# A change to a kernel

A Trainium2 kernel in raw Bass. Each change is traced through the code before it is run; then its result is given, and at the end why.

## The inputs

From the reference program:

~~~python
kernel_name = 'mk_cond_seq_d2_seqx_r8_a44a9b'
~~~

The reference program's inputs, by name, type and shape:

~~~text
x: float32 [16, 128, 128]
cond_1024: float32 [16, 128]
mask_BxS_bk1: bool [16, 128]
L0_cond_norm1_w: float32 [128]
L0_cond_film1_w: float32 [128, 256]
L0_cond_film1_b: float32 [256]
L0_cond_q_w: float32 [128, 128]
L0_cond_q_b: float32 [128]
L0_cond_k_w: float32 [128, 128]
L0_cond_k_b: float32 [128]
L0_cond_v_w: float32 [128, 128]
L0_cond_v_b: float32 [128]
L0_cond_proj_w: float32 [128, 128]
L0_cond_proj_b: float32 [128]
L0_cond_norm2_w: float32 [128]
L0_cond_film2_w: float32 [128, 256]
L0_cond_film2_b: float32 [256]
L0_cond_mlp_w1: float32 [128, 512]
L0_cond_mlp_b1: float32 [512]
L0_cond_mlp_w2: float32 [512, 128]
L0_cond_mlp_b2: float32 [128]
L1_cond_qkv_w: float32 [384, 128]
L1_cond_qkv_b: float32 [384]
L1_cond_proj_w: float32 [128, 128]
L1_cond_proj_b: float32 [128]
L1_cond_fc1_w: float32 [512, 128]
L1_cond_fc1_b: float32 [512]
L1_cond_fc2_w: float32 [128, 512]
L1_cond_fc2_b: float32 [128]
L1_cond_ada_w: float32 [768, 128]
L1_cond_ada_b: float32 [768]
~~~

## The kernel

This version passes the check below. Parts that the changes do not touch are left out, as marked.

~~~python
from contextlib import ExitStack
import concourse.bass as bass
from concourse import mybir
F32 = mybir.dt.float32
F32R = mybir.dt.float32r
BF16 = mybir.dt.bfloat16
I32 = mybir.dt.int32
ALU = mybir.AluOpType
ACT = mybir.ActivationFunctionType
AX = mybir.AxisListType
B, N, C = 16, 128, 128
H, HD = 16, 8
F = 4 * C
FC = F // C
G = 4
# ... lines 16 to 18 left out
MROW = 12
# ... lines 20 to 33 left out
def build(nc, x, weights, rows, mask, mask_t, gates, out):
    with ExitStack() as ctx:
        def sb(name, shape, dt=F32):
            return ctx.enter_context(nc.sbuf_tensor(name, shape, dt))
        def sem(name):
            return ctx.enter_context(nc.semaphore(name))
        W = sb("W", [128, W_ALL])
        R = sb("R", [128, R_ALL])
        xs = sb("xs", [N, B, C])
        xb = sb("xb", [N, B, C])
# ... lines 44 to 52 left out
        ident = sb("ident", [128, 128])
        identb = sb("identb", [128, 128], BF16)
        xn = [sb(f"xn{u}", [N, G, C]) for u in range(2)]
# ... lines 56 to 65 stand in the diff
        arden = sb("arden", [N, 2, G])
        wvp = sb("wvp", [C, C])
# ... lines 68 to 76 left out
        gate = sb("gate", [N, B, 2, C])
        pbias1 = sb("pbias1", [N, C])
        bcol1 = sb("bcol1", [C, N])
        gtmp = sb("gtmp", [N, G, C])
        mask_i = sb("mask_i", [128, B, N], I32)
        maskt_i = sb("maskt_i", [N, B], I32)
        valid = sb("valid", [N, B])
        mod32 = sb("mod32", [128, 32])
        sel_f = sb("sel_f", [128, 4])
        row_amp = sb("row_amp", [128, 1])
# ... lines 87 to 93 stand in the diff
        qbv = [sb(f"qbv{u}", [N, C]) for u in range(2)]
        qk = [sb(f"qk{u}", [N, 2, H, HD]) for u in range(2)]
# ... lines 96 to 107 stand in the diff
        onT = [sb(f"onT{u}", [C, N]) for u in range(2)]
        attn = [sb(f"attn{u}", [N, C]) for u in range(2)]
        ps = ctx.enter_context(nc.psum_tensor("ps", [128, 8, 512], F32))
        def bank(i):
            return ps[:, i, :].rearrange("p (g n) -> p g n", g=G)
# ... lines 113 to 120 left out
        COL = {"q_b": 0, "k_b": 1, "v_b": 2, "n1": 3, "n2": 4, "film1": 5, "film2": 7, "mlp_b1": 9}
        COL1 = {"ada": 0, "v_b": 6, "fc1": 7}
# ... lines 123 to 132 stand in the diff
        PER_GROUP = 2 * G + 2
        def stats_end(k, g):
            return PER_GROUP * (G * k + g + 1)
        def settled(eng):
            eng.sem_inc(s["settled"], 1)
        def batch(t, b):
            return t[:, bass.ds(b, 1), :].rearrange("p a c -> p (a c)")
        block = ctx.enter_context(nc.Block())
        @block.sync
        def _(sp):
            sp.dma_start(xs[:, 0:G], x[:, 0:G]).then_inc(s["x_in0"], 16)
            for n, (a, b) in enumerate((("q", "x_end"), ("ada", "qkv"), ("mlp1", "m_end"), ("qkv", None))):
                a, b = W_AT[a], W_AT[b] if b else W_ALL
                sp.dma_start(W[:, a:b], weights[:, a:b]).then_inc(s[("w_attn0", "w_ada", "w_mlp0", "w_block1")[n]], 16)
                if n == 0:
                    for g in range(1, 4):
                        sp.dma_start(xs[:, G * g:G * g + G], x[:, G * g:G * g + G]).then_inc(s[f"x_in{g}"], 16)
# ... lines 150 to 152 left out
            sp.dma_start(gate[:], gates.rearrange("b f -> (b f)").partition_broadcast(128)).then_inc(s["gate_in"], 16)
# ... lines 154 to 158 left out
        def _(pe):
            mm = nc.tensor.matmul
            def transposes(dst, src, signal):
                for j in range(G):
                    ins = nc.tensor.transpose(dst[:, j], src[:, j], ident[:])
# ... lines 164 to 167 left out
            def a_qkv(g):
# ... lines 169 to 173 left out
                for j in range(G):
                    ins = mm(bank(3)[:, j], hT[u][:, j], wvp[:], start=True, stop=True, skip_group_check=True)
                ins.then_inc(s["a_V"], 1)
            def a_scores(g):
# ... lines 178 to 180 left out
                for j in range(G):
                    ins = mm(bank(4 + 3 * u)[:, j], qT[u][:, j], kT[u][:, j], start=True, stop=True, skip_group_check=True)
# ... lines 183 to 187 left out
            def a_weighted(g):
# ... lines 189 to 191 left out
                for j in range(G):
                    ins = mm(bank(6)[:, j], pT0[g % 2][:, j], v0[g % 2][:, j], start=True, stop=True, skip_group_check=True)
                ins.then_inc(s["a_PV"], 1)
            def m_norm(p, g, t_bank):
                pe.wait_ge(s[p + "xn"], g + 1)
                if g:
                    pe.wait_ge(s[p + "h"], g)
                transposes(bank(t_bank), xn[g % 2], s[p + "T"])
            def m_up(p, g, w1, h_bank, chunks=range(FC)):
                for f in chunks:
# ... lines 202 to 205 left out
                    mm(ps[:, h_bank + f, :], w(w1, C, C * f), hT[g % 2][:], start=True, stop=True).then_inc(s[p + "M1"], 1)
            def m_down(p, g, w2, o_bank):
# ... lines 208 to 210 left out
                for j in range(G):
                    for f in range(FC):
                        ins = mm(bank(o_bank)[:, j], hid[g % 2][:, f, j], w(w2, C, C * f),
                                 start=(f == 0), stop=(f == FC - 1), skip_group_check=True)
                ins.then_inc(s[p + "M2"], 1)
            def front_a(b, u):
                pe.wait_ge(s["c_xc"], b + 1)
                nc.tensor.transpose(ps[:, 6, 0:N], xc[u][:], ident[:]).then_inc(s["c_Tx"], 1)
            def front_b(b, u):
                pe.wait_ge(s["c_h"], b + 1)
                mm(ps[:, 4, 0:2 * C], hc[u][:], w("qkv", 2 * C), start=True, stop=True).then_inc(s["c_QK"], 1)
                mm(ps[:, 7, 0:C], hc[u][:], w("qkv", C, 2 * C), start=True, stop=True).then_inc(s["c_V"], 1)
            def split_rows(u, n, t):
                return qkx[u][:, n].rearrange("n (t r) s d -> n t (r s d)", t=4)[:, t]
            def front_q(b, u):
                pe.wait_ge(s["c_lo"], 2 * b + 1)
                for t in range(4):
                    ins = nc.tensor.transpose(bank(6)[:, t], split_rows(u, 0, t), ident[:])
# ... lines 229 to 274 stand in the diff
                    pe.wait_ge(s["c_v"], b + 1)
                    if not isinstance(b, int) or b:
# ... lines 277 to 286 stand in the diff
                pe.wait_ge(s["c_oT"], b + 1)
                for e in range(2):
                    ins = nc.tensor.transpose(ps[:, 5, 128 * e:128 * e + 128], oT[u][:, e], ident[:])
                ins.then_inc(s["c_T2"], 1)
            def back_b(b, u):
                pe.wait_ge(s["c_on"], b + 1)
                nc.tensor.transpose(ps[:, 4, 0:N], on[u][:].rearrange("n h d -> n (h d)"), ident[:]).then_inc(s["c_T3"], 1)
# ... lines 294 to 324 stand in the diff
                ins = mm(ps[:, 7, B * j:B * j + B], w(("film1", "film2")[j // 2], C, C * (j % 2)), w("cond", B),
                         start=(j == 0), stop=True, skip_group_check=True)
            ins.then_inc(s["film_mm"], 1)
# ... lines 328 to 330 left out
            mm(ps[:, 6, 0:C], w("vt"), w("proj"), start=True, stop=True).then_inc(s["wvp_mm"], 1)
            pe.wait_ge(s["bcol_ok"], 1)
            mm(ps[:, 5, 0:C], bcol[:], w("proj"), start=True, stop=True).then_inc(s["wvp_mm"], 1)
# ... lines 334 to 349 left out
            m_norm("b_", 1, 0)
# ... lines 351 to 353 left out
            pe.wait_ge(s["w_ada"], 16)
            pe.wait_ge(s["silu_ok"], 1)
# ... lines 356 to 361 stand in the diff
                         skip_group_check=True)
            ins.then_inc(s["gate_mm"], 1)
# ... lines 364 to 367 left out
            mm(ps[:, 6, 0:C], bcol1[:], w("proj1"), start=True, stop=True).then_inc(s["bias_mm"], 1)
            m_norm("b_", 2, 0)
            m_down("b_", 0, "mlp2", 5)
            m_up("b_", 2, "mlp1", 1)
            m_norm("b_", 3, 0)
# ... lines 373 to 377 left out
            front_a(0, 0)
            pe.wait_ge(s["b_gelu"], 4 * FC)
            front_b(0, 0)
# ... lines 381 to 395 stand in the diff
            m_norm("d_", 1, 6)
            back_a(B - 1, 1)
            m_up("d_", 0, "fc1", 0, range(2))
            back_b(B - 1, 1)
            m_up("d_", 0, "fc1", 0, range(2, 4))
            back_c(B - 1, 1)
            m_up("d_", 1, "fc1", 0)
            m_norm("d_", 2, 6)
            m_down("d_", 0, "fc2", 7)
# ... lines 405 to 411 left out
        def _(act):
            a = nc.scalar.activation
            act.dma_start(W[:, 0:W_AT["q"]], weights[:, 0:W_AT["q"]]).then_inc(s["w_film"], 16)
            act.dma_start(R[:, :], rows.partition_broadcast(128)).then_inc(s["rows_in"], 16)
            act.dma_start(mask_i[:], mask.rearrange("b n -> (b n)").partition_broadcast(128)).then_inc(s["mask_in"], 16)
            act.dma_start(maskt_i[:], mask_t).then_inc(s["mask_in"], 16)
            act.wait_ge(s["w_film"], 16)
            a(cond_e[:], w("cond", B), ACT.Exp, scale=-1.0).then_inc(s["silu_e"], 1)
            def affine(p, g, k, src):
                act.wait_ge(s[p + "T"], g + 1)
                for j in range(G):
                    b = G * g + j
                    ins = a(hT[g % 2][:, j], src[:, j], ACT.Identity, bias=shift[:, k, b:b + 1],
# ... lines 425 to 463 left out
            def front_h(b, u):
                act.wait_ge(s["c_Tx"], b + 1)
                act.wait_ge(s["ada_ok"], 1)
                a(hc[u][:], ps[:, 6, 0:N], ACT.Identity, bias=shift[:, 2, bass.ds(b, 1)],
                  scale=scale[:, 2, bass.ds(b, 1)]).then_inc(s["c_h"], 1)
            def front_v(b, u):
                act.wait_ge(s["c_V"], b + 1)
                v = ps[:, 7, 0:C].rearrange("n (a k d) -> n a k d", k=2, d=HD)
                slots = vx[u][:].rearrange("n (a z) -> n a z", z=64)
                for k in range(2):
                    ins = a(slots[:, :, 48 * k:48 * k + HD], v[:, :, k], ACT.Copy)
                ins.then_inc(s["c_v"], 1)
            def front_hi(b, u):
                for n, (ready, slots, signal) in enumerate((("c_q", slice(0, 2), "c_hiq"), ("c_k", slice(0, 4, 2), "c_hik"))):
                    act.wait_ge(s[ready], b + 1)
                    a(qkx[u][:, n, :, slots].bitcast(F32R), qk[u][:, n].unsqueeze(2).broadcast_to((N, H, 2, HD)),
                      ACT.Copy).then_inc(s[signal], 1)
# ... lines 481 to 486 stand in the diff
                    a(pT[u][:, 2 * e:2 * e + 2], ps[:, 2 * e:2 * e + 2, :].rearrange("n r (t q) -> n r t q", t=4),
                      ACT.Exp, scale=HD ** -0.5).then_inc(s["c_exp"], 1)
# ... lines 489 to 517 stand in the diff
            gelus("d_", 0, ACT.Gelu_apprx_tanh, "cols1", COL1["fc1"], 0)
            gelus("d_", 1, ACT.Gelu_apprx_tanh, "cols1", COL1["fc1"], 0)
            affine("d_", 2, 3, bank(6))
            gelus("d_", 2, ACT.Gelu_apprx_tanh, "cols1", COL1["fc1"], 0)
            affine("d_", 3, 3, bank(6))
            gelus("d_", 3, ACT.Gelu_apprx_tanh, "cols1", COL1["fc1"], 0)
        @block.vector
        def _(dve):
            v = nc.vector
            v.memset(half[:], -0.5).then_inc(s["half_ok"], 1)
            def statistics(k, g):
                ok = s["stats_ok"]
                base = stats_end(k, g) - PER_GROUP
                if base:
                    dve.wait_ge(ok, base)
                for j in range(G):
                    v.bn_stats(bn[:, j], xs[:, G * g + j]).then_inc(ok, 1)
                for j in range(G):
                    dve.wait_ge(ok, base + j + 1)
                    v.bn_aggr(agg[:, j], bn[:, j]).then_inc(ok, 1)
                ve = var_eps[:, k, G * g:G * g + G]
                dve.wait_ge(ok, base + 2 * G)
# ... lines 540 to 547 left out
            def m_norm(p, k, g):
                dve.wait_ge(s[p + "pow"], g + 1)
                if g > 1:
                    dve.wait_ge(s[p + "T"], g - 1)
                for j in range(G):
                    b = G * g + j
                    if k == 1:
                        ins = v.tensor_scalar(xn[g % 2][:, j], xs[:, b], rstd[:, 1, b:b + 1], None, ALU.mult)
                    else:
                        ins = v.tensor_scalar(xn[g % 2][:, j], xs[:, b], mean[:, 1, b:b + 1], rstd[:, 3, b:b + 1],
                                              ALU.subtract, ALU.mult)
                ins.then_inc(s[p + "xn"], 1)
# ... lines 560 to 626 left out
            def b_residual(g):
# ... lines 628 to 630 left out
                v.tensor_tensor(xs[:, b:b + G], bank(5), xb[:, b:b + G], ALU.add).then_inc(s["b_res"], 1)
                dve.wait_ge(s["b_res"], g + 1)
                statistics(2, g)
            def d_residual(g):
# ... lines 635 to 638 left out
                v.tensor_tensor(gmul[g % 2][:], bank(7), gate[:, b:b + G, 1, :], ALU.mult).then_inc(s["d_gm"], 1)
                dve.wait_ge(s["d_gm"], g + 1)
                dve.wait_ge(s["d_xb"], g + 1)
                v.tensor_tensor(xs[:, b:b + G], gmul[g % 2][:], xb[:, b:b + G], ALU.add).then_inc(s["d_res"], 1)
            dve.wait_ge(s["a_res"], 12)
            statistics(1, 2)
# ... lines 645 to 651 stand in the diff
                                      1.0 if n < 2 else 0.0, ALU.add, ALU.add)
            ins.then_inc(s["ada_ok"], 1)
            dve.wait_ge(s["gate_mm"], 1)
# ... lines 655 to 662 stand in the diff
            v.tensor_scalar(row_amp[:], mod32[:, MROW:MROW + 1], -MASKED, None, ALU.mult)
            v.tensor_scalar(row_neg[:], mod32[:, MROW:MROW + 1], MASKED, None, ALU.mult).then_inc(s["selc_ok"], 1)
            dve.wait_ge(s["bias_mm"], 1)
            v.tensor_tensor(pbias1[:], ps[:, 6, 0:C], row("proj1_b"), ALU.add).then_inc(s["pbias_ok"], 1)
            b_residual(0)
            m_norm("b_", 1, 3)
            b_residual(1)
            b_residual(2)
            def front_x(b, u):
                if not isinstance(b, int) or b >= 2:
                    dve.wait_ge(s["c_Tx"], b - 1)
                settled(dve)
                v.tensor_scalar(xc[u][:], batch(xs, b), mean[:, 0, bass.ds(b, 1)], rstd[:, 2, bass.ds(b, 1)],
                                ALU.subtract, ALU.mult).then_inc(s["c_xc"], 1)
            def front_qk(b, u):
                dve.wait_ge(s["c_QK"], b + 1)
                dve.wait_ge(s["c_qbv"], b + 1)
                settled(dve)
                v.scalar_tensor_tensor(out=qk[u][:, 0].rearrange("n h d -> n (h d)"), in0=ps[:, 4, 0:C],
                                       scalar=valid[:, bass.ds(b, 1)], in1=qbv[u][:], op0=ALU.mult, op1=ALU.add)\
                    .then_inc(s["c_q"], 1)
                v.tensor_tensor(qk[u][:, 1].rearrange("n h d -> n (h d)"), ps[:, 4, C:2 * C], row("qk_b", C, C), ALU.add)\
                    .then_inc(s["c_k"], 1)
# ... lines 686 to 699 stand in the diff
                dve.wait_ge(s["c_nm"], 4 * b + 1)
                settled(dve)
                v.scalar_tensor_tensor(out=rest, in0=m, scalar=valid[:, bass.ds(b, 1)], in1=nm[u][:, :, 0:4],
                                       op0=ALU.mult, op1=ALU.subtract).then_inc(s["c_nm"], 1)
                dve.wait_ge(s["c_nm"], 4 * b + 2)
                v.tensor_copy(nm[u][:, :, 4:8], rest).then_inc(s["c_nm"], 1)
                dve.wait_ge(s["c_nm"], 4 * b + 3)
# ... lines 707 to 713 stand in the diff
                v.reciprocal(rden[u][:], o[:, :, HD]).then_inc(s["c_rden"], 1)
                dve.wait_ge(s["c_rden"], b + 1)
                v.tensor_tensor(on[u][:], o[:, :, 0:HD], rden[u][:].unsqueeze(2).broadcast_to((N, 16, HD)), ALU.mult)\
                    .then_inc(s["c_on"], 1)
            def turned_o(b, u):
                dve.wait_ge(s["c_T3"], b + 1)
                v.tensor_copy(onT[u][:], ps[:, 4, 0:N]).then_inc(s["c_onT"], 1)
            def gated(b, u):
                dve.wait_ge(s["c_pr"], b + 1)
                dve.wait_ge(s["gate_in"], 16)
                settled(dve)
                v.tensor_tensor(attn[u][:], ps[:, 5, 0:C], gate[:, bass.ds(b, 1), 0, :].rearrange("p a c -> p (a c)"),
                                ALU.mult).then_inc(s["c_at"], 1)
            def next_statistics(b):
                dve.wait_ge(s["c_res"], b + 1)
                settled(dve)
                v.bn_stats(bn_c[:], batch(xs, b)).then_inc(s["c_st"], 1)
                dve.wait_ge(s["c_st"], 4 * b + 1)
                settled(dve)
                v.bn_aggr(agg_c[:], bn_c[:]).then_inc(s["c_st"], 1)
                dve.wait_ge(s["c_st"], 4 * b + 2)
# ... lines 735 to 774 stand in the diff
            m_norm("d_", 3, 2)
            next_statistics(B - 1)
            d_residual(0)
            m_norm("d_", 3, 3)
# ... lines 779 to 782 left out
        def _(pool):
            p = nc.gpsimd
            for m in (ident, identb):
                p.memset(m[:], 0.0).then_inc(s["ident_ok"], 1)
            pool.wait_ge(s["ident_ok"], 2)
# ... lines 788 to 793 stand in the diff
                else:
                    pool.wait_ge(s["c_st"], 4 * G * (g + 1))
# ... lines 796 to 798 left out
            def bias_add(g, bias, signal):
                b = G * g
                p.tensor_tensor(xb[:, b:b + G], xs[:, b:b + G], bias.unsqueeze(1).broadcast_to((N, G, C)), ALU.add)\
                    .then_inc(signal, 1)
            def a_norm(g):
# ... lines 804 to 807 left out
                for j in range(G):
                    b = G * g + j
                    ins = p.tensor_scalar(xn[g % 2][:, j], xs[:, b], rstd[:, 0, b:b + 1], 0.0, ALU.mult, ALU.add)
                ins.then_inc(s["a_xn"], 1)
# ... lines 812 to 814 left out
            p.tensor_scalar(bcol[:], ident[:], 0.0, col("cols0", COL["v_b"]), ALU.mult, ALU.add).then_inc(s["bcol_ok"], 1)
# ... lines 816 to 825 left out
            p.tensor_scalar(bcol1[:], ident[:], 0.0, col("cols1", COL1["v_b"]), ALU.mult, ALU.add).then_inc(s["bcol_ok"], 1)
# ... lines 827 to 830 left out
                pool.wait_ge(s["a_res"], G * (g + 1))
                bias_add(g, row("mlp_b2"), s["b_xb"])
            for u in range(2):
                p.memset(vx[u][:], 0.0).then_inc(s["c_vinit"], 1)
                p.memset(nm[u][:], 0.0).then_inc(s["c_vinit"], 1)
            pool.wait_ge(s["c_vinit"], 4)
            for u in range(2):
# ... lines 838 to 863 stand in the diff
                    pool.wait_ge(s[signal], b + 1)
                    p.tensor_tensor(qkx[u][:, n, :, lo].bitcast(F32R), qk[u][:, n].unsqueeze(2).broadcast_to((N, H, 2, HD)),
                                    qkx[u][:, n, :, hi], ALU.subtract).then_inc(s["c_lo"], 1)
            def residual(b, u):
                pool.wait_ge(s["c_at"], b + 1)
# ... lines 869 to 879 stand in the diff
            pool.wait_ge(s["gate_in"], 16)
# ... lines 881 to 897 stand in the diff
                                ALU.mult).then_inc(s["d_gp"], 1)
                pool.wait_ge(s["d_gp"], g + 1)
                p.tensor_tensor(xb[:, b:b + G], xs[:, b:b + G], gtmp[:], ALU.add).then_inc(s["d_xb"], 1)
                pool.wait_ge(s["d_xb"], g + 1)
# ... lines 902 to 908 stand in the diff
            root(3, 3, s["d_pow"])
            for g in range(1, 4):
                d_bias(g)
def kernel(**inputs):
    import numpy as np
    import concourse.bacc as bacc
    from concourse.bass_utils import run_bass_kernel_spmd
    a = {k: np.asarray(v) for k, v in inputs.items()}
    l0 = {k[8:]: v for k, v in a.items() if k.startswith("L0_cond_")}
    l1 = {k[8:]: v for k, v in a.items() if k.startswith("L1_cond_")}
# ... lines 919 to 926 stand in the diff
                         l0["film2_b"], l0["mlp_b1"]),
# ... lines 928 to 936 stand in the diff
    in_map = {
        "x": np.ascontiguousarray(a["x"].transpose(1, 0, 2)),
        "weights": np.ascontiguousarray(np.concatenate([packed[n] for n, size in _W if size], axis=1)),
        "rows": np.concatenate([l0["proj_b"], l0["mlp_b2"], l1["qkv_b"][:2 * C], l1["proj_b"], l1["fc2_b"],
                                ada_b[2], ada_b[5]]),
        "mask": a["mask_BxS_bk1"].astype(np.int32),
        "mask_t": np.ascontiguousarray(a["mask_BxS_bk1"].T).astype(np.int32),
# ... lines 944 to 951 left out
~~~

## The check

Each version is built for the chip and then run in the instruction-level simulator with its race detector on. The run must end, and the outputs must be finite and agree with the reference within bounds. A version can fail by a data race, a semaphore race, a deadlock, NaN or inf, wrong values, a read of memory that it has not written, or a refusal by the build. The simulator fills memory that was never written with NaN and refuses most reads of bytes that still belong to an earlier tile. The race detector takes semaphore waits and drains, with what follows from them, as order. Queue order serves between TensorE's matmuls and transposes, except in the row-tile case below; on another engine it does not order a compute instruction's write after an earlier compute instruction's read, whatever the distance. It also counts as data races, when nothing orders them, two engines on one PSUM bank and 32-partition quadrant, reads included; two matmuls from different row tiles of one tiling mode into one bank and quadrant; and two Pool instructions in which different Q7 cores both read or both write the same 16 partitions, the cores being counted from each operand's start partition. A wait on an engine's compute instruction covers its earlier compute instructions. Most reads of SBUF or PSUM bytes last written under another tensor's name are refused, padding included.

## Change 1, to the kernel above

~~~diff
--- before.py
+++ after.py
@@ -56,10 +56,8 @@
         hT = [sb(f"hT{u}", [C, G, N]) for u in range(2)]
         scale = sb("scale", [C, 4, B])
         shift = sb("shift", [C, 4, B])
-        qT = [sb(f"qT{u}", [C, G, N]) for u in range(2)]
-        kT = [sb(f"kT{u}", [C, G, N]) for u in range(2)]
-        v0 = [sb(f"av{u}", [N, G, C]) for u in range(2)]
-        p0 = [sb(f"ap{u}", [N, G, N]) for u in range(2)]
+        shared = sb("shared", [128, 8, G, N])
+        qT, kT, v0, p0 = ([shared[:, 2 * n + u] for u in range(2)] for n in range(4))
         pT0 = [sb(f"apT{u}", [N, G, N]) for u in range(2)]
         amax = sb("amax", [N, 2, G])
         aden = sb("aden", [N, 2, G])
@@ -87,7 +85,12 @@
         row_neg = sb("row_neg", [128, 1])
         mask_term = sb("mask_term", [128, B, N], BF16)
         sel_base = sb("sel_base", [128, 4, N], BF16)
-        pick_mask = sb("pick_mask", [128, N], BF16)
+        upto = sb("upto", [128, 128])
+        mask_b = sb("mask_b", [128, B, N], BF16)
+        first = sb("first", [N, B])
+        nofirst = [sb(f"nofirst{u}", [N, N]) for u in range(2)]
+        keep = [sb(f"keep{u}", [N, N]) for u in range(2)]
+        turn_k = [sb(f"turn_k{u}", [N, N], F32R) for u in range(2)]
         sel = [sb(f"sel{u}", [128, 4, N], BF16) for u in range(2)]
         xc = [sb(f"xc{u}", [N, C]) for u in range(2)]
         hc = [sb(f"hc{u}", [C, N]) for u in range(2)]
@@ -96,12 +99,14 @@
         qkx = [sb(f"qkx{u}", [N, 2, H, 4, HD]) for u in range(2)]
         qxT = [sb(f"qxT{u}", [128, 4, N], F32R) for u in range(2)]
         kxT = [sb(f"kxT{u}", [128, 4, N], F32R) for u in range(2)]
+        qdiag = [sb(f"qdiag{u}", [128, 4, 4, N], F32R) for u in range(2)]
+        kdiag = [sb(f"kdiag{u}", [128, 4, 4, N], F32R) for u in range(2)]
         vx = [sb(f"vx{u}", [N, 8 * 64]) for u in range(2)]
         nmax = [sb(f"nmax{u}", [N, 16]) for u in range(2)]
         mrest = [sb(f"mrest{u}", [N, 16]) for u in range(2)]
         nm = [sb(f"nm{u}", [N, 4, 32], BF16) for u in range(2)]
         nmT = [sb(f"nmT{u}", [128, N], BF16) for u in range(2)]
-        pT = [sb(f"pT{u}", [N, 4, 4, N]) for u in range(2)]
+        pT = [shared[:, 4 * u:4 * u + 4] for u in range(2)]
         oT = [sb(f"oT{u}", [128, 2, N]) for u in range(2)]
         rden = [sb(f"rden{u}", [N, 16]) for u in range(2)]
         on = [sb(f"on{u}", [N, 16, HD]) for u in range(2)]
@@ -123,10 +128,10 @@
         names = """settled x_in0 x_in1 x_in2 x_in3 w_film w_attn0 w_ada w_mlp0 w_block1 rows_in mask_in gate_out gate_in y_out
             ident_ok half_ok stats_ok film_mm film_one film_ok silu_e silu_one silu_ok
             ada_mm ada_ok gate_mm gate_ok bias_mm wvp_mm wvp_ok bias_ok bcol_ok pbias_ok
-            valid_ok mod32_ok selc_ok mterm_ok selbase_ok pick_ok c_vinit
+            valid_ok mod32_ok selc_ok mterm_ok selbase_ok upto_ok maskb_ok diag_ok c_first c_keep c_turn c_vinit
             a_pow a_xn a_xb a_T a_h a_Q a_K a_V a_qT a_kT a_v a_S a_max a_exp a_PT a_pT a_PV a_rden a_res
             b_pow b_xn b_xb b_T b_h b_M1 b_gelu b_M2 b_res
-            c_pow c_xb c_gp c_nv c_sel c_qbv c_xc c_Tx c_h c_QK c_V c_q c_k c_v c_hiq c_hik c_lo c_Tq c_Tk c_qT c_kT
+            c_pow c_xb c_gp c_nv c_sel c_qbv c_xc c_Tx c_h c_QK c_V c_q c_k c_v c_hiq c_hik c_lo c_Tq c_Tk c_qT c_kT c_qd c_kd
             c_S c_max c_nm c_NT c_nmT c_ST c_exp c_PV c_oT c_T2 c_rden c_on c_T3 c_onT c_pr c_at c_res c_st
             d_pow d_xn d_xb d_T d_h d_M1 d_gelu d_M2 d_gm d_gp d_res""".split()
         s = {n: sem(n) for n in names}
@@ -229,46 +234,45 @@
                 ins.then_inc(s["c_Tq"], 1)
             def front_k(b, u):
                 pe.wait_ge(s["c_lo"], 2 * b + 2)
+                pe.wait_ge(s["c_turn"], b + 1)
                 pe.wait_ge(s["c_v"], b + 1)
                 for t in range(4):
-                    ins = nc.tensor.transpose(bank(7)[:, t], split_rows(u, 1, t), ident[:])
+                    ins = mm(bank(7)[:, t], split_rows(u, 1, t).bitcast(F32R), turn_k[u][:], start=True, stop=True,
+                             skip_group_check=True)
                 ins.then_inc(s["c_Tk"], 1)
             def rows_of(r):
                 return slice(32 * r, 32 * r + 32)
-            def scores(b, u, e, first):
-                if e == 0:
-                    pe.wait_ge(s["c_sel"], b + 1)
-                if not first:
-                    pe.wait_ge(s["c_exp"], 2 * b + e - 1)
-                for r in (2 * e, 2 * e + 1):
-                    mm(ps[:, r, :], pick_mask[rows_of(r), :], sel[u][rows_of(r)], start=True, stop=False,
-                       skip_group_check=True)
-                if e == 0:
-                    pe.wait_ge(s["c_qT"], b + 1)
-                    pe.wait_ge(s["c_kT"], b + 1)
+            def scores(b, u, back):
+                pe.wait_ge(s["c_qT"], b + 1)
+                pe.wait_ge(s["c_kd"], b + 1)
                 for t in range(4):
-                    for r in (2 * e, 2 * e + 1):
-                        ins = mm(bank(r)[:, t], qxT[u][rows_of(r), t], kxT[u][rows_of(r), t], start=False, stop=True,
+                    if back and t % 2 == 0:
+                        pe.wait_ge(s["c_exp"], 2 * b + t // 2 - 1)
+                    ins = mm(ps[:, t, :], qxT[u][:, t], kdiag[u][:, t], start=True, stop=True)
+                    if t % 2:
+                        ins.then_inc(s["c_S"], 1)
+            def scores_t(b, u):
+                pe.wait_ge(s["c_kT"], b + 1)
+                pe.wait_ge(s["c_qd"], b + 1)
+                for t in range(4):
+                    if t % 2 == 0:
+                        pe.wait_ge(s["c_max"], 2 * b + t // 2 + 1)
+                    mm(ps[:, t, :], kxT[u][:, t], qdiag[u][:, t], start=True, stop=False, skip_group_check=True)
+            def turn_maxima(b, u, front):
+                if front:
+                    pe.wait_ge(s["c_k"], b + 2)
+                pe.wait_ge(s["c_nm"], 4 * b + 4)
+                nc.tensor.transpose(ps[:, 4, 256:256 + N // 2].bitcast(BF16), nm[u][:].rearrange("n r k -> n (r k)"),
+                                    identb[:]).then_inc(s["c_NT"], 1)
+            def subtract_maxima(b, u):
+                pe.wait_ge(s["c_nmT"], b + 1)
+                pe.wait_ge(s["c_sel"], b + 1)
+                for t in range(4):
+                    for r in range(4):
+                        ins = mm(bank(t)[:, r], sel[u][rows_of(r), t], nmT[u][rows_of(r), :], start=False, stop=True,
                                  skip_group_check=True)
-                ins.then_inc(s["c_S"], 1)
-            def scores_t(b, u, e):
-                pe.wait_ge(s["c_max"], 2 * b + e + 1)
-                for t in range(4):
-                    for r in (2 * e, 2 * e + 1):
-                        mm(bank(r)[:, t], kxT[u][rows_of(r), t], qxT[u][rows_of(r), t], start=(t == 0), stop=False,
-                           skip_group_check=True)
-            def turn_maxima(b, u):
-                pe.wait_ge(s["c_nm"], 4 * b + 4)
-                nc.tensor.transpose(ps[:, 6, 0:N // 2].bitcast(BF16), nm[u][:].rearrange("n r k -> n (r k)"),
-                                    identb[:]).then_inc(s["c_NT"], 1)
-            def subtract_maxima(b, u, e):
-                if e == 0:
-                    pe.wait_ge(s["c_nmT"], b + 1)
-                for t in range(4):
-                    for r in (2 * e, 2 * e + 1):
-                        ins = mm(bank(r)[:, t], sel[u][rows_of(r), t], nmT[u][rows_of(r), :], start=False, stop=True,
-                                 skip_group_check=True)
-                ins.then_inc(s["c_ST"], 1)
+                    if t % 2:
+                        ins.then_inc(s["c_ST"], 1)
             def weighted(b, u, e):
                 pe.wait_ge(s["c_exp"], 2 * b + e + 1)
                 if e == 0:
@@ -277,10 +281,11 @@
                         pe.wait_ge(s["c_at"], b)
                     else:
                         pe.wait_ge(s["b_res"], 4)
-                v = vx[u][:].rearrange("n (e t s c) -> n e t s c", e=2, t=4, s=2)
+                v = vx[u][:].rearrange("n (e j s c) -> n e j s c", e=2, j=4, s=2)
+                p = pT[u].rearrange("n (e t) (k s) q -> n e (t k) s q", e=2, k=2)
                 for s2 in range(2):
-                    for t in range(4):
-                        ins = mm(ps[32 * t:32 * t + 32, 5, N * e:N * e + N], v[:, e, t, s2], pT[u][:, 2 * e + s2, t],
+                    for j in range(4):
+                        ins = mm(ps[32 * j:32 * j + 32, 5, N * e:N * e + N], v[:, e, j, s2], p[:, e, j, s2],
                                  start=(s2 == 0), stop=(s2 == 1), skip_group_check=True)
                 ins.then_inc(s["c_PV"], 1)
             def back_a(b, u):
@@ -294,31 +299,28 @@
             def back_c(b, u):
                 pe.wait_ge(s["c_onT"], b + 1)
                 mm(ps[:, 5, 0:C], onT[u][:], w("proj1"), start=True, stop=True).then_inc(s["c_pr"], 1)
-            def step(b, u, first=False, last=False):
-                scores(b, u, 0, first)
-                scores(b, u, 1, first)
-                if not last:
-                    front_a(b + 1, 1 - u)
-                if not first:
+            def step(b, u, back=True, front=True, ahead=True):
+                scores(b, u, back)
+                if front:
+                    front_b(b + 1, 1 - u)
+                if back:
                     weighted(b - 1, 1 - u, 0)
                     weighted(b - 1, 1 - u, 1)
-                if not last:
-                    front_b(b + 1, 1 - u)
-                scores_t(b, u, 0)
-                turn_maxima(b, u)
-                scores_t(b, u, 1)
-                subtract_maxima(b, u, 0)
-                subtract_maxima(b, u, 1)
-                if not first:
+                scores_t(b, u)
+                if back:
                     back_a(b - 1, 1 - u)
-                if not last:
+                if front:
                     front_q(b + 1, 1 - u)
-                    pe.wait_ge(s["c_k"], b + 2)
-                if not first:
+                turn_maxima(b, u, front)
+                subtract_maxima(b, u)
+                if back:
                     back_b(b - 1, 1 - u)
-                if not last:
+                if front:
                     front_k(b + 1, 1 - u)
-                if not first:
+                if ahead:
+                    pe.wait_ge(s["c_qT"], b + 2)
+                    front_a(b + 2, u)
+                if back:
                     back_c(b - 1, 1 - u)
             pe.wait_ge(s["w_film"], 16)
             for j in range(4):
@@ -356,6 +358,9 @@
             for n, j in enumerate((1, 4, 0, 3)):
                 ins = mm(ps[:, 6, B * n:B * n + B], w("ada", C, C * j), silu[:], start=(n == 0), stop=True,
                          skip_group_check=True)
+            pe.wait_ge(s["upto_ok"], 2)
+            pe.wait_ge(s["valid_ok"], 1)
+            ins = mm(ps[:, 6, 4 * B:5 * B], upto[:], valid[:], start=False, stop=True, skip_group_check=True)
             ins.then_inc(s["ada_mm"], 1)
             for n, j in enumerate((2, 5)):
                 ins = mm(ps[0:B, 7, C * n:C * n + C], silu[:], w("ada", C, C * j), start=(n == 0), stop=True,
@@ -381,15 +386,16 @@
             m_down("b_", 3, "mlp2", 5)
             front_q(0, 0)
             front_k(0, 0)
-            pe.wait_ge(s["pick_ok"], 1)
+            pe.wait_ge(s["c_qT"], 1)
+            front_a(1, 1)
             pe.wait_ge(s["c_vinit"], 8)
-            step(0, 0, first=True)
+            step(0, 0, back=False)
             step(1, 1)
             with pe.Fori(0, B // 2 - 2) as i:
                 step(2 * i + 2, 0)
                 step(2 * i + 3, 1)
-            step(B - 2, 0)
-            step(B - 1, 1, last=True)
+            step(B - 2, 0, ahead=False)
+            step(B - 1, 1, front=False, ahead=False)
             m_norm("d_", 0, 6)
             weighted(B - 1, 1, 0)
             weighted(B - 1, 1, 1)
@@ -481,6 +487,12 @@
             def front_q(b, u):
                 act.wait_ge(s["c_Tq"], b + 1)
                 a(qxT[u][:], bank(6), ACT.Copy).then_inc(s["c_qT"], 1)
+            def front_qdiag(b, u):
+                act.wait_ge(s["c_qT"], b + 1)
+                for r in range(4):
+                    rows = slice(32 * r, 32 * r + 32)
+                    ins = a(qdiag[u][rows, :, r], qxT[u][rows], ACT.Copy)
+                ins.then_inc(s["c_qd"], 1)
             def weights_of(b, u):
                 for e in range(2):
                     act.wait_ge(s["c_ST"], 2 * b + e + 1)
@@ -489,29 +501,34 @@
             def back_o(b, u):
                 act.wait_ge(s["c_PV"], 2 * b + 2)
                 a(oT[u][:], ps[:, 5, 0:2 * N].rearrange("p (e n) -> p e n", e=2), ACT.Copy).then_inc(s["c_oT"], 1)
-            def step(b, u, first=False, last=False):
-                if not last:
-                    front_h(b + 1, 1 - u)
-                if not first:
-                    back_o(b - 1, 1 - u)
-                if not last:
+            def step(b, u, back=True, front=True, ahead=True):
+                if front:
                     front_v(b + 1, 1 - u)
                     front_hi(b + 1, 1 - u)
+                if back:
+                    back_o(b - 1, 1 - u)
+                if front:
+                    front_q(b + 1, 1 - u)
                 weights_of(b, u)
-                if not last:
-                    front_q(b + 1, 1 - u)
+                if front:
+                    front_qdiag(b + 1, 1 - u)
+                if ahead:
+                    front_h(b + 2, u)
             front_h(0, 0)
             act.wait_ge(s["c_vinit"], 4)
             front_v(0, 0)
             front_hi(0, 0)
             front_q(0, 0)
-            step(0, 0, first=True)
+            act.wait_ge(s["diag_ok"], 4)
+            front_qdiag(0, 0)
+            front_h(1, 1)
+            step(0, 0, back=False)
             step(1, 1)
             with act.Fori(0, B // 2 - 2) as i:
                 step(2 * i + 2, 0)
                 step(2 * i + 3, 1)
-            step(B - 2, 0)
-            step(B - 1, 1, last=True)
+            step(B - 2, 0, ahead=False)
+            step(B - 1, 1, front=False, ahead=False)
             affine("d_", 0, 3, bank(6))
             back_o(B - 1, 1)
             affine("d_", 1, 3, bank(6))
@@ -645,7 +662,12 @@
             m_norm("b_", 1, 2)
             dve.wait_ge(s["a_res"], 16)
             statistics(1, 3)
+            dve.wait_ge(s["mask_in"], 32)
+            v.tensor_copy(valid[:], maskt_i[:]).then_inc(s["valid_ok"], 1)
+            dve.wait_ge(s["valid_ok"], 1)
             dve.wait_ge(s["ada_mm"], 1)
+            v.scalar_tensor_tensor(out=first[:], in0=ps[:, 6, 4 * B:5 * B], scalar=1.0, in1=valid[:], op0=ALU.is_equal,
+                                   op1=ALU.mult)
             for n, j in enumerate((1, 4, 0, 3)):
                 dst = scale[:, 2 + n, :] if n < 2 else shift[:, n, :]
                 ins = v.tensor_scalar(dst, ps[:, 6, B * n:B * n + B], col("cols1", COL1["ada"] + j),
@@ -655,8 +677,6 @@
             v.tensor_tensor(gate_rows[:].rearrange("b g c -> b (g c)"), ps[0:B, 7, 0:2 * C], row("gate_b", 2 * C)[0:B, :],
                             ALU.add).then_inc(s["gate_ok"], 1)
             dve.wait_ge(s["ident_ok"], 4)
-            dve.wait_ge(s["mask_in"], 32)
-            v.tensor_copy(valid[:], maskt_i[:]).then_inc(s["valid_ok"], 1)
             v.tensor_reduce(mod32[:], ident[:].rearrange("p (r k) -> p k r", r=4), AX.X, ALU.add).then_inc(s["mod32_ok"], 1)
             dve.wait_ge(s["mod32_ok"], 1)
             v.tensor_reduce(sel_f[:], mod32[:, 0:12].rearrange("p (k t) -> p t k", t=4), AX.X, ALU.add)
@@ -686,14 +706,19 @@
             def front_k(b, u):
                 dve.wait_ge(s["c_Tk"], b + 1)
                 v.tensor_copy(kxT[u][:], bank(7)).then_inc(s["c_kT"], 1)
+                dve.wait_ge(s["c_kT"], b + 1)
+                for r in range(4):
+                    rows = slice(32 * r, 32 * r + 32)
+                    ins = v.tensor_copy(kdiag[u][rows, :, r], kxT[u][rows])
+                ins.then_inc(s["c_kd"], 1)
             def maxima(b, u, e):
                 dve.wait_ge(s["c_S"], 2 * b + e + 1)
                 v.tensor_reduce(nmax[u][:, 8 * e:8 * e + 8],
-                                ps[:, 2 * e:2 * e + 2, :].rearrange("n r (t k) -> n (r t) k", t=4), AX.X, ALU.max,
+                                ps[:, 2 * e:2 * e + 2, :].rearrange("n t (r k) -> n (t r) k", r=4), AX.X, ALU.max,
                                 negate=True).then_inc(s["c_max"], 1)
             def split_max(b, u):
-                m = nmax[u][:].rearrange("n (r t) -> n r t", r=4)
-                rest = mrest[u][:].rearrange("n (r t) -> n r t", r=4)
+                m = nmax[u][:].rearrange("n (t r) -> n r t", r=4)
+                rest = mrest[u][:].rearrange("n (t r) -> n r t", r=4)
                 dve.wait_ge(s["c_max"], 2 * b + 2)
                 settled(dve)
                 v.tensor_scalar(nm[u][:, :, 0:4], m, valid[:, bass.ds(b, 1)], None, ALU.mult).then_inc(s["c_nm"], 1)
@@ -707,7 +732,7 @@
                 v.tensor_tensor(nm[u][:, :, 8:12], rest, nm[u][:, :, 4:8], ALU.subtract).then_inc(s["c_nm"], 1)
             def turned_max(b, u):
                 dve.wait_ge(s["c_NT"], b + 1)
-                v.tensor_copy(nmT[u][:], ps[:, 6, 0:N // 2].bitcast(BF16)).then_inc(s["c_nmT"], 1)
+                v.tensor_copy(nmT[u][:], ps[:, 4, 256:256 + N // 2].bitcast(BF16)).then_inc(s["c_nmT"], 1)
             def normalise(b, u):
                 o = ps[:, 5, 0:256].rearrange("n (h z) -> n h z", z=16)
                 dve.wait_ge(s["c_T2"], b + 1)
@@ -735,40 +760,43 @@
                 settled(dve)
                 v.tensor_copy(mean[:, 1, bass.ds(b, 1)], agg_c[:, 0:1]).then_inc(s["c_st"], 1)
                 v.tensor_scalar(var_eps[:, 3, bass.ds(b, 1)], agg_c[:, 1:2], EPS, None, ALU.add).then_inc(s["c_st"], 1)
-            def step(b, u, first=False, last=False, second=False):
-                if not last:
-                    front_x(b + 1, 1 - u)
+            def step(b, u, back=True, front=True, ahead=True, stats=True):
                 maxima(b, u, 0)
+                if front:
+                    front_qk(b + 1, 1 - u)
                 maxima(b, u, 1)
                 split_max(b, u)
-                if not last:
-                    front_qk(b + 1, 1 - u)
                 turned_max(b, u)
-                if not first and not second:
+                if back:
+                    normalise(b - 1, 1 - u)
+                if ahead:
+                    front_x(b + 2, u)
+                if back:
+                    turned_o(b - 1, 1 - u)
+                if front:
+                    front_k(b + 1, 1 - u)
+                if back:
+                    gated(b - 1, 1 - u)
+                if stats:
                     next_statistics(b - 2)
-                if not first:
-                    normalise(b - 1, 1 - u)
-                    turned_o(b - 1, 1 - u)
-                if not last:
-                    front_k(b + 1, 1 - u)
-                if not first:
-                    gated(b - 1, 1 - u)
             dve.wait_ge(s["c_pow"], 1)
             front_x(0, 0)
             front_qk(0, 0)
             b_residual(3)
+            dve.wait_ge(s["diag_ok"], 4)
             front_k(0, 0)
+            front_x(1, 1)
             dve.wait_ge(s["c_pow"], 4)
-            step(0, 0, first=True)
-            step(1, 1, second=True)
+            step(0, 0, back=False, stats=False)
+            step(1, 1, stats=False)
             with dve.Fori(0, B // 2 - 2) as i:
                 step(2 * i + 2, 0)
                 step(2 * i + 3, 1)
-            step(B - 2, 0)
-            step(B - 1, 1, last=True)
+            step(B - 2, 0, ahead=False)
+            step(B - 1, 1, front=False, ahead=False)
             m_norm("d_", 3, 0)
+            m_norm("d_", 3, 1)
             next_statistics(B - 2)
-            m_norm("d_", 3, 1)
             normalise(B - 1, 1)
             turned_o(B - 1, 1)
             gated(B - 1, 1)
@@ -788,6 +816,10 @@
             for m in (ident, identb):
                 p.affine_select(out=m[:], in_=m[:], compare_op=ALU.not_equal, fill=1.0, base=0,
                                 pattern=[[-1, 128]], channel_multiplier=1).then_inc(s["ident_ok"], 1)
+            p.memset(upto[:], 1.0).then_inc(s["upto_ok"], 1)
+            pool.wait_ge(s["upto_ok"], 1)
+            p.affine_select(out=upto[:], in_=upto[:], compare_op=ALU.is_ge, fill=0.0, base=0,
+                            pattern=[[1, 128]], channel_multiplier=-1).then_inc(s["upto_ok"], 1)
             def root(k, g, signal):
                 if k < 3:
                     pool.wait_ge(s["stats_ok"], stats_end(k, g))
@@ -838,26 +870,40 @@
                 for k in range(2):
                     z = vx[u][:].rearrange("n (a z) -> n a z", z=64)[:, :, 48 * k + HD:48 * k + HD + 1]
                     p.memset(z, 1.0).then_inc(s["c_vinit"], 1)
+            for m in qdiag + kdiag:
+                p.memset(m[:], 0.0).then_inc(s["diag_ok"], 1)
+            pool.wait_ge(s["mask_in"], 32)
+            p.tensor_scalar(mask_b[:].rearrange("p b n -> p (b n)"), mask_i[:].rearrange("p b n -> p (b n)"), 1.0, 0.0,
+                            ALU.mult, ALU.add).then_inc(s["maskb_ok"], 1)
             pool.wait_ge(s["selc_ok"], 1)
             p.tensor_scalar(mask_term[:].rearrange("p b n -> p (b n)"), mask_i[:].rearrange("p b n -> p (b n)"),
                             row_amp[:, 0:1], row_neg[:, 0:1], ALU.mult, ALU.add).then_inc(s["mterm_ok"], 1)
             root(2, 0, s["c_pow"])
             p.tensor_copy(sel_base[:], sel_f[:].unsqueeze(2).broadcast_to((128, 4, N))).then_inc(s["selbase_ok"], 1)
-            p.tensor_copy(pick_mask[:], mod32[:, MROW:MROW + 1].broadcast_to((128, N))).then_inc(s["pick_ok"], 1)
             def prepare(b, u):
-                if not isinstance(b, int) or b >= 2:
-                    pool.wait_ge(s["c_ST"], 2 * b - 2)
                 settled(pool)
                 p.tensor_tensor(qbv[u][:], row("qk_b"), valid[:, bass.ds(b, 1)].broadcast_to((N, C)), ALU.mult)\
                     .then_inc(s["c_qbv"], 1)
+                one = first[:, bass.ds(b, 1)].broadcast_to((N, N))
+                p.tensor_tensor(nofirst[u][:], ident[:], one, ALU.subtract).then_inc(s["c_first"], 1)
+                p.tensor_tensor(gtmp[:, u], gate[:, bass.ds(b, 1), 0, :].rearrange("p a c -> p (a c)"), pbias1[:], ALU.mult)\
+                    .then_inc(s["c_gp"], 1)
+                pool.wait_ge(s["c_first"], b + 1)
+                settled(pool)
+                p.tensor_tensor(keep[u][:], nofirst[u][:], mask_b[:, bass.ds(b, 1), :].rearrange("p a n -> p (a n)"),
+                                ALU.mult).then_inc(s["c_keep"], 1)
+                pool.wait_ge(s["c_gp"], b + 1)
+                settled(pool)
+                p.tensor_tensor(batch(xb, b), batch(xs, b), gtmp[:, u], ALU.add).then_inc(s["c_xb"], 1)
+                pool.wait_ge(s["c_keep"], b + 1)
+                settled(pool)
+                p.tensor_tensor(turn_k[u][:], keep[u][:], one, ALU.add).then_inc(s["c_turn"], 1)
+                if not isinstance(b, int) or b >= 2:
+                    pool.wait_ge(s["c_ST"], 2 * b - 2)
+                    settled(pool)
                 p.tensor_tensor(sel[u][:], sel_base[:], mask_term[:, bass.ds(b, 1), :].broadcast_to((128, 4, N)), ALU.add)\
                     .then_inc(s["c_sel"], 1)
                 p.tensor_copy(nm[u][:, :, MROW], valid[:, bass.ds(b, 1)].broadcast_to((N, 4))).then_inc(s["c_nv"], 1)
-                p.tensor_tensor(gtmp[:, u], gate[:, bass.ds(b, 1), 0, :].rearrange("p a c -> p (a c)"), pbias1[:], ALU.mult)\
-                    .then_inc(s["c_gp"], 1)
-                pool.wait_ge(s["c_gp"], b + 1)
-                settled(pool)
-                p.tensor_tensor(batch(xb, b), batch(xs, b), gtmp[:, u], ALU.add).then_inc(s["c_xb"], 1)
             def lower(b, u):
                 for n, (hi, lo, signal) in enumerate(((slice(0, 2), slice(2, 4), "c_hiq"),
                                                       (slice(0, 4, 2), slice(1, 4, 2), "c_hik"))):
@@ -869,11 +915,12 @@
                 pool.wait_ge(s["c_xb"], b + 1)
                 settled(pool)
                 p.tensor_tensor(batch(xs, b), attn[u][:], batch(xb, b), ALU.add).then_inc(s["c_res"], 1)
-            def step(b, u, first=False, last=False):
-                if not last:
-                    prepare(b + 1, 1 - u)
+            def step(b, u, back=True, front=True, ahead=True):
+                if front:
                     lower(b + 1, 1 - u)
-                if not first:
+                if ahead:
+                    prepare(b + 2, u)
+                if back:
                     residual(b - 1, 1 - u)
             pool.wait_ge(s["mterm_ok"], 1)
             pool.wait_ge(s["selbase_ok"], 1)
@@ -881,17 +928,19 @@
             pool.wait_ge(s["pbias_ok"], 1)
             pool.wait_ge(s["valid_ok"], 1)
             pool.wait_ge(s["c_vinit"], 8)
+            pool.wait_ge(s["maskb_ok"], 1)
             prepare(0, 0)
             root(2, 1, s["c_pow"])
+            prepare(1, 1)
             lower(0, 0)
             root(2, 2, s["c_pow"])
             root(2, 3, s["c_pow"])
-            step(0, 0, first=True)
+            step(0, 0, back=False)
             step(1, 1)
             with pool.Fori(0, B // 2 - 2) as i:
                 step(2 * i + 2, 0)
                 step(2 * i + 3, 1)
-            step(B - 2, 0)
+            step(B - 2, 0, ahead=False)
             def d_bias(g):
                 b = G * g
                 p.tensor_tensor(gtmp[:], gate[:, b:b + G, 1, :], row("fc2_b").unsqueeze(1).broadcast_to((N, G, C)),
@@ -902,7 +951,7 @@
             root(3, 0, s["d_pow"])
             root(3, 1, s["d_pow"])
             root(3, 2, s["d_pow"])
-            step(B - 1, 1, last=True)
+            step(B - 1, 1, front=False, ahead=False)
             residual(B - 1, 1)
             pool.wait_ge(s["c_res"], B)
             d_bias(0)
@@ -919,8 +968,6 @@
     def columns(*vectors):
         cols = np.concatenate([v.reshape(-1, 128) for v in vectors]).T
         return np.concatenate([cols, np.zeros((128, 16 - cols.shape[1]), np.float32)], axis=1)
-    order = np.arange(C).reshape(4, 2, 2, HD).transpose(1, 0, 2, 3).reshape(-1)
-    qkv = l1["qkv_w"].T
     packed = {
         "cond": a["cond_1024"].T, "film1": l0["film1_w"], "film2": l0["film2_w"],
         "cols0": columns(l0["q_b"], l0["k_b"], l0["v_b"], l0["norm1_w"], l0["norm2_w"], l0["film1_b"],
@@ -928,9 +975,9 @@
         "q": l0["q_w"], "k": l0["k_w"], "vt": l0["v_w"].T, "proj": l0["proj_w"], "mlp1": l0["mlp_w1"],
         "mlp2": l0["mlp_w2"].reshape(FC, 128, C).transpose(1, 0, 2).reshape(128, F),
         "ada": l1["ada_w"].T,
-        "cols1": columns(l1["ada_b"], l1["qkv_b"][2 * C:][order], l1["fc1_b"]),
-        "qkv": np.concatenate([qkv[:, :2 * C], qkv[:, 2 * C:][:, order]], axis=1),
-        "proj1": l1["proj_w"].T[order], "fc1": l1["fc1_w"].T,
+        "cols1": columns(l1["ada_b"], l1["qkv_b"][2 * C:], l1["fc1_b"]),
+        "qkv": l1["qkv_w"].T,
+        "proj1": l1["proj_w"].T, "fc1": l1["fc1_w"].T,
         "fc2": l1["fc2_w"].T.reshape(FC, 128, C).transpose(1, 0, 2).reshape(128, F),
     }
     ada_b = l1["ada_b"].reshape(6, C)
~~~

### Trace

1. Hunks in order.
- `shared` [128,8,G,N] now holds `qT,kT,v0,p0` and both `pT`.
- `pick_mask` goes; `upto, mask_b, first, nofirst, keep, turn_k, qdiag, kdiag` come.
- Names: `pick_ok` leaves; `upto_ok maskb_ok diag_ok c_first c_keep c_turn c_qd c_kd` arrive.
- PE: `front_k` becomes a matmul with `turn_k`; scores use all 128 rows, one bank per `t`; `turn_maxima` moves to bank 4; `subtract_maxima` writes `bank(t)[:, r]`; `weighted` and `step` are reordered.
- PE adds an `upto` x `valid` matmul in bank 6, columns 64:80, and an early `front_a(1, 1)`.
- ACT adds `front_qdiag` and a new step order.
- DVE moves `valid`, adds `first` and the `kdiag` copies, changes the maxima indices and step order.
- Pool adds `upto`, the diagonal memsets and `mask_b`; `prepare` runs two batches ahead.
- Host: the `order` permutation is gone.

2. `shared`. `qT,kT,v0,p0` take slots 0-1, 2-3, 4-5, 6-7; `pT[0]` takes 0:4 and `pT[1]` 4:8. Could `pT` overwrite attention data still being read? ACT writes `pT` after `c_ST`, a PE increment issued long after the PE reads of those slots; that wait covers them. The tensor name is the same, so no read under another name arises.

3. Head order. `split_rows(u, n, t)` gives heads 4t..4t+3 at rows 32r, so head 4t+r sits in bank t, columns 128r. In `weighted`, head 8e+2j+s must be `pT[2e + j//2][2*(j%2)+s]`. The rearrange `"n (e t) (k s) q -> n e (t k) s q"` gives j = 2t+k and row 2k+s. The strides are 512 for t and 256 for k, which merge. Output row 32j+16s matches head 8e+2j+s in natural order, so dropping the host permutation agrees.

4. `first`. `upto[p, m]` is 1 where m >= p, so the matmul gives a running count of valid rows. Does `start=False` add to stale data? The n=0 matmul with `start=True` clears the bits of bank 6 over all quadrants; columns 64:80 are untouched afterwards, so the write overwrites, as the Trainium skill's PSUM page states for such groups. DVE waits `valid_ok` 1 and `ada_mm` 1 before `first`. PE waits `valid_ok`, which DVE now raises before its `ada_mm` wait, so no cycle. Pool reads `first` after `pbias_ok`, a later DVE increment that covers it.

5. `turn_k` is `(ident - first) * mask + first`: a valid key keeps its column, an invalid one receives the first valid key. The row maximum over valid keys is therefore kept. Is `turn_k[u]` rewritten too soon? `prepare(b+2, u)` follows `lower(b+1)`, which waits `c_hiq`; that follows DVE's `front_qk(b+1)`, then PE's `front_b(b+1)`, issued after `front_k(b)`. Closed. The same chain covers `qbv[u]`.

6. Pool reuse. `nofirst`, `keep` and `gtmp[:, u]` recur every two batches. The intervening `prepare(b+1)` waits on its own `c_first`, which covers the readers from batch b. `sel[u]` for batch b+2 waits `c_ST >= 2b+2`, the count after `subtract_maxima(b)`. For b=0 that is 2. Does this cycle? PE reaches that point after `front_q(1)`, which needs `c_lo` 3; `lower(1)` precedes `prepare(2)` on Pool. Closed.

7. `nm[u][:, :, MROW]` raises `c_nv`, which no printed wait uses. Is it ordered before `turn_maxima`? `lower(0)` follows both `prepare(0)` and `prepare(1)`, and `front_q` waits on `c_lo`. For b=2, `lower(2)` in step 1 follows `prepare(2)` in step 0, and PE takes `front_q(2)` before `turn_maxima(2)`. Closed.

8. Diagonals. Pool zeroes the four tensors; ACT and DVE wait `diag_ok` 4 before the first diagonal copies. Only four row blocks are rewritten each time. PE waits `c_kd`/`c_qd`. A rewrite of `kdiag[u]` follows `c_Tk` of the new batch, well after PE's earlier `scores`. Pool memsets on F32R storage are a builder matter that the printed lines cannot settle.

9. Bank 4. `turn_maxima` with `front` waits `c_k` b+2, so DVE's reads of Q and K have ended; `back_b` waits `c_on`, which follows `turned_max` on DVE. For `turn_maxima` and `back_b`, closed by those waits.

10. Banks 0-3, first batch. `scores(0, 0, back=False)` issues four K=128 matmuls, bank t each. `scores_t` waits `c_max` 1 before banks 0-1 and 2 before banks 2-3, then overwrites with K=128. These use the whole array, so no two row tiles meet.

11. `subtract_maxima(0, 0)`: after `c_nmT` 1 and `c_sel` 1, for t=0 it issues
`mm(bank(t)[:, r], sel[u][rows_of(r), t], nmT[u][rows_of(r), :], start=False, stop=True,` for r = 0, 1, 2, 3.
The operands start at partitions 0, 32, 64 and 96 with K=32, so the row tiles are 0, 1, 2 and 3. The outputs are columns 0:128, 128:256, 256:384 and 384:512 of bank 0, on all 128 partitions, hence all four quadrants.
Does anything separate them? Nothing stands in the inner loop but the matmuls; `then_inc` comes only after odd t, and no PE wait falls between.
The Trainium skill's PSUM page says different row tiles cannot access one bank at the same time, software must order them, and two such TensorE writes to one bank and quadrant raise a collision; disjoint columns do not help. PE queue order does not serve across row tiles under the check.

12. Was that spread over banks before? The removed line wrote `bank(r)[:, t]`, so row tile r always had bank r: for t=0, tiles 0 and 1 went to banks 0 and 1. The transposed layout puts all four into one bank. The old `scores` also paired `bank(r)` with `rows_of(r)`; the new `scores` avoids tiles through the diagonals, but the subtraction still uses them.

13. Remaining places. `weighted` uses K=128 with column tiles 32j in bank 5, distinct quadrants per j. `maxima` index 8e + 4t' + r agrees with `"n (t r) -> n r t"` and with `sel` picking row k with k % 4 == t. In the next trips, and in the last at b=15, `subtract_maxima` repeats step 11.

14. Weighing. Values and waits trace through. The row-tile conflict in step 11 is certain on the first call, at b=0, t=0, between r=0 and r=1, on any schedule. The only competitor is a build refusal over F32R memsets or fills, which nothing printed supports. The forecast is a data race reported as a PSUM conflict in `subtract_maxima(0, 0)`.

Verdict before the run: it fails with a data race (chance of passing: 5 in 100).

### Result

The version was refused by the build.

~~~text
AssertionError: memset: ap has dtype dt.float32r, which MEMSET cannot write (the compiler back end fails NEFF generation with NCC_IXCG864, an ISA check); memset a float32 bitcast of the access pattern instead, ap.bitcast(dt.float32), which fills it with the constant's float32 bits (a float32r matmul truncates the low 12 mantissa bits of whatever the tile holds)
  line 996, in kernel: build(nc, *aps, gates, out)
  line 810, in build: @block.gpsimd
  line 874, in _: p.memset(m[:], 0.0).then_inc(s["diag_ok"], 1)
~~~

## Trying a fix

The message says that MEMSET cannot write float32r. Step 8 left this open. The new loop `for m in qdiag + kdiag` fills four F32R tiles through `m[:]`, so the build stops at the first. They need the same zero bits through a float32 bitcast. `turn_k` is F32R but never memset.

Two hidden faults remain. Step 11's row tiles share a bank; a block-diagonal `nmT` lets one K=128 matmul per `t` replace them and keeps the transposed layout. Also, PE now runs `front_b(b + 1)` before `weighted(b - 1)`, so `c_V` lets ACT's `front_v(b + 1)` overwrite `vx[1 - u]` while `weighted(b - 1)` reads it. Running `back_o(b - 1)` first supplies the `c_PV` wait.

~~~diff
--- before.py
+++ after.py
@@ -106,5 +106,5 @@
         mrest = [sb(f"mrest{u}", [N, 16]) for u in range(2)]
         nm = [sb(f"nm{u}", [N, 4, 32], BF16) for u in range(2)]
-        nmT = [sb(f"nmT{u}", [128, N], BF16) for u in range(2)]
+        nmT = [sb(f"nmT{u}", [128, 4, N], BF16) for u in range(2)]
         pT = [shared[:, 4 * u:4 * u + 4] for u in range(2)]
         oT = [sb(f"oT{u}", [128, 2, N]) for u in range(2)]
@@ -269,7 +269,5 @@
                 pe.wait_ge(s["c_sel"], b + 1)
                 for t in range(4):
-                    for r in range(4):
-                        ins = mm(bank(t)[:, r], sel[u][rows_of(r), t], nmT[u][rows_of(r), :], start=False, stop=True,
-                                 skip_group_check=True)
+                    ins = mm(ps[:, t, :], sel[u][:, t], nmT[u][:], start=False, stop=True, skip_group_check=True)
                     if t % 2:
                         ins.then_inc(s["c_ST"], 1)
@@ -503,10 +501,9 @@
                 a(oT[u][:], ps[:, 5, 0:2 * N].rearrange("p (e n) -> p e n", e=2), ACT.Copy).then_inc(s["c_oT"], 1)
             def step(b, u, back=True, front=True, ahead=True):
+                if back:
+                    back_o(b - 1, 1 - u)
                 if front:
                     front_v(b + 1, 1 - u)
                     front_hi(b + 1, 1 - u)
-                if back:
-                    back_o(b - 1, 1 - u)
-                if front:
                     front_q(b + 1, 1 - u)
                 weights_of(b, u)
@@ -520,5 +517,5 @@
             front_hi(0, 0)
             front_q(0, 0)
-            act.wait_ge(s["diag_ok"], 4)
+            act.wait_ge(s["diag_ok"], 6)
             front_qdiag(0, 0)
             front_h(1, 1)
@@ -733,5 +730,8 @@
             def turned_max(b, u):
                 dve.wait_ge(s["c_NT"], b + 1)
-                v.tensor_copy(nmT[u][:], ps[:, 4, 256:256 + N // 2].bitcast(BF16)).then_inc(s["c_nmT"], 1)
+                for r in range(4):
+                    rows = slice(32 * r, 32 * r + 32)
+                    ins = v.tensor_copy(nmT[u][rows, r], ps[rows, 4, 256:256 + N // 2].bitcast(BF16))
+                ins.then_inc(s["c_nmT"], 1)
             def normalise(b, u):
                 o = ps[:, 5, 0:256].rearrange("n (h z) -> n h z", z=16)
@@ -784,5 +784,5 @@
             front_qk(0, 0)
             b_residual(3)
-            dve.wait_ge(s["diag_ok"], 4)
+            dve.wait_ge(s["diag_ok"], 6)
             front_k(0, 0)
             front_x(1, 1)
@@ -871,6 +871,6 @@
                     z = vx[u][:].rearrange("n (a z) -> n a z", z=64)[:, :, 48 * k + HD:48 * k + HD + 1]
                     p.memset(z, 1.0).then_inc(s["c_vinit"], 1)
-            for m in qdiag + kdiag:
-                p.memset(m[:], 0.0).then_inc(s["diag_ok"], 1)
+            for m in [t[:].bitcast(F32) for t in qdiag + kdiag] + [t[:] for t in nmT]:
+                p.memset(m, 0.0).then_inc(s["diag_ok"], 1)
             pool.wait_ge(s["mask_in"], 32)
             p.tensor_scalar(mask_b[:].rearrange("p b n -> p (b n)"), mask_i[:].rearrange("p b n -> p (b n)"), 1.0, 0.0,
~~~

The float32 views are legal for the memset. The zeros in `nmT` keep each head's subtraction apart, and no 32-row tile is left in `subtract_maxima`. `diag_ok` now reaches 6, and both waits count all six. `back_o(b - 1)` needs only PE work whose inputs ACT gave in the previous step, so no cycle follows. The two larger `nmT` tiles add 1536 bytes per partition, which likely fits. The main risk is a further race in lines left out. Chance of passing: 75 in 100.

The patched version passed the check.

The build now accepts the memsets and the simulator run passes; the patched version was not run on a chip. The patch cures the refusal; its other hunks were not tested alone. `front_hi` gives up its place ahead of `back_o(b - 1)`, though by the printed waits, of these two moved calls, only `front_v` needs that order; moving `front_v` alone should do. The forecast's "only PE work whose inputs ACT gave" is false: `scores` waits on `c_kd`, `weighted` on `c_at`, both from DVE.

## Why change 1 failed

The deciding rule comes from the message: MEMSET takes its dtype from the access pattern it is given, and float32r is not one it can write. A float32 view fills the same bytes, and 0.0 has all bits zero, so nothing is lost to truncation.

Before the change the printed `F32R` tensors `qxT` and `kxT` were filled by ACT and DVE copies, and the printed memsets of `ident`, `identb`, `vx` and `nm` target `F32` or `BF16`.

On a chip. The build refuses this version, so no program exists and nothing reaches a chip.

The trace in hindsight. Step 8 reached the line but left it: "Pool memsets on F32R storage are a builder matter that the printed lines cannot settle". Step 14 then turned that open point into "nothing printed supports" a refusal. The operand's dtype was never tested against MEMSET, although these are the only printed memsets of an `F32R` tensor. A build refusal also precedes any race, so the open point outranked step 11.

Step 11's four row tiles in one bank remain a sound fault by the check's rule, though no run reached it. The patched version lacks it: one K=128 matmul per `t` covers the bank.

Step 1 names ACT's new order, but no step traced it against `vx`. At b=1 the wait on `c_V` leaves the write of `vx[0]` by `front_v(2, 0)` unordered with the reads by `weighted(0, 0, e)`: a second likely race, not run. The patched version puts `front_v` after `back_o`, which waits on `c_PV`. Step 14's "Values and waits trace through" was therefore too strong.

To carry over. When a change adds a memset, check the dtype of its access pattern first: MEMSET cannot write a float32r pattern, and the cure that the message gives is a float32 bitcast of it. Settle such operand legality before ranking any race.
